# A change to a kernel

A Trainium2 kernel in raw Bass. Each change is traced through the code before it is run; then its result is given, and at the end why.

## The inputs

From the reference program:

~~~python
kernel_name = 'mk_recurrent_d2_jaxref_r8_f7e1cc'
~~~

The reference program's inputs, by name, type and shape:

~~~text
L0_attn_x: float32 [4, 256, 256]
L0_attn_Wq: float32 [256, 256]
L0_attn_Wk: float32 [256, 256]
L0_attn_Wv: float32 [256, 256]
L0_attn_Wo: float32 [256, 256]
L0_ffn_router_weight: float32 [16, 256]
L0_ffn_router_bias: float32 [16]
L0_ffn_gate_up_proj: float32 [16, 256, 512]
L0_ffn_gate_up_proj_bias: float32 [16, 512]
L0_ffn_down_proj: float32 [16, 256, 256]
L0_ffn_down_proj_bias: float32 [16, 256]
L1_attn_Wqk: float32 [256, 256]
L1_attn_bqk: float32 [256]
L1_attn_Wv: float32 [256, 256]
L1_attn_bv: float32 [256]
L1_attn_Wu: float32 [256, 256]
L1_attn_bu: float32 [256]
L1_attn_Wo: float32 [256, 256]
L1_attn_bo: float32 [256]
L1_attn_ln_g: float32 [256]
L1_attn_ln_b: float32 [256]
L1_ffn_router_w: float32 [256, 32]
L1_ffn_w_gate: float32 [32, 256, 96]
L1_ffn_w_up: float32 [32, 256, 96]
L1_ffn_w_down: float32 [32, 96, 256]
L1_ffn_ws_gate: float32 [256, 512]
L1_ffn_ws_up: float32 [256, 512]
L1_ffn_ws_down: float32 [512, 256]
~~~

## The kernel

This version passes the check below. Parts that the changes do not touch are left out, as marked.

~~~python
import concourse.bass as bass
from concourse import mybir
from contextlib import ExitStack
P = 128
D = 256
KD = D // P
TOK = 1024
NTT = TOK // P
TOPK = 4
HEADS, DH = 16, 16
BATCH, SEQ = 4, 256
HALF = 8
MASKED = 1.0e30
E0, F0 = 16, 256
E1, F1 = 32, 96
SH = 512
LIMIT, ALPHA = 7.0, 1.702
EPS = 1e-5
PARTS = 2.0 ** 15
HALF_ROWS = P // 2
# ... lines 21 to 23 left out
NT0, NT1 = tiles_needed(E0, P), tiles_needed(E1, HALF_ROWS)
C_ID, C_IOTA, C_TOK, C_MASK, C_TRI, C_BD, C_PMOD, C_PART, C_HALF, C_END = (0, 128, 256, 264, 520, 648, 776, 777, 778, 779)
# ... lines 26 to 39 left out
    for w, scale in ((0, -np.float32(DH) ** -0.5), (1, np.float32(1.0))):
# ... lines 41 to 46 left out
def build_program(nc, x, consts, wqkv0, wo0, wr0, rb0, gub0, dnb0, gu0, dn0,
# ... lines 48 to 51 left out
    with ctx:
# ... lines 53 to 57 left out
        ys_dram = [nc.dram_tensor(f"sorted_rows{n}", (nt * P, D), f32, kind="Internal").ap()
                   for n, nt in ((0, NT0), (1, NT1))]
        cst = sb("cst", [P, C_END])
        ident = cst[:, C_ID:C_ID + P]
# ... lines 62 to 73 left out
        big = sb("experts", [P, E0 * KD * 2 * F0 + E0 * KD * D])
# ... lines 75 to 77 left out
        gw = big[:, 0:4 * KD * 2 * F0].rearrange("p (s n) -> p s n", s=4)
        gu1_sb, dn1_sb = big[:, 0:GU1], big[0:F1, GU0:]
# ... lines 80 to 88 left out
        wo0_sb = sb("wo0", [P, KD, D])
# ... lines 90 to 92 left out
        bias_bf = sb("bias_bf", [P, 2 * F0 + D], bf16)
        gub_bf, dnb_bf = bias_bf[0:96, 0:2 * F0], bias_bf[:, 2 * F0:]
        xr = sb("xr", [P, NTT, D])
        xn = sb("xn", [P, NTT, D])
        att = sb("att", [P, 8192])
        til = sb("til", [P, 5120])
# ... lines 99 to 102 left out
        heads_qk = [big[:, at:at + 4096].rearrange("p (w q t) -> p w q t", w=2, q=4) for at in (4096, 8192)]
# ... lines 104 to 107 left out
        kvb = til[:, 0:512].rearrange("p (s g n) -> p s g n", s=2, g=2)
        xnT1 = att[:, 6144:8192].rearrange("p (k t) -> p k t", k=KD)
        rows1 = att[:, 0:6144].rearrange("p (w t n) -> p w t n", w=3, t=NTT)
        q1T = xn[:, :, :].rearrange("p t n -> p (t n)").rearrange("p (g t) -> p g t", g=2)
        xg = til[:, 0:1024].rearrange("p (s n) -> p s n", s=4)
        xgT = til[:, 1024:1536].rearrange("p (s k t) -> p s k t", s=2, k=KD)
        gbuf = til[:, 1536:2048].rearrange("p (s n) -> p s n", s=2)
        ubuf = til[:, 2048:2560].rearrange("p (s n) -> p s n", s=2)
# ... lines 116 to 123 stand in the diff
        shg = big[:, 6144:10240].rearrange("p (h m t) -> p h m t", h=2, m=4)
        shs = til[:, 2048:3072].rearrange("p (s t) -> p s t", s=2)
        a1T = til[:, 3072:3584].rearrange("p (s k t) -> p s k t", s=2, k=KD)
        fbuf = til[:, 3584:4096].rearrange("p (s n) -> p s n", s=2)
        fsig = til[:, 512:1536].rearrange("p (s n) -> p s n", s=4)
# ... lines 129 to 132 left out
        bmat = til[:, 2048:3072].bitcast(fp16).rearrange("p (i h n j) -> p i h n j", i=NTT, h=2, j=2)
        eqt = til[:, 3072:4096].bitcast(fp16).rearrange("p (i h n j) -> p i h n j", i=NTT, h=2, j=2)
# ... lines 135 to 137 left out
        ftanh, fsil, oTs = (rou[:, at:at + 512].rearrange("p (t n) -> p t n", t=2) for at in (2048, 2560, 3072))
# ... lines 139 to 144 left out
        wt_full, wt_rest = (rou[:, at:at + P].rearrange("p (t e) -> p t e", t=NTT) for at in (1024, 1152))
# ... lines 146 to 169 left out
        texi = sb("texi", [P, P], i32)
        selc = sb("selc", [96, NT0], bf16)
        bcol = sb("bcol", [P, 4, NT0])
# ... lines 173 to 175 left out
        wtile = sb("wtile", [P, NT1])
# ... lines 177 to 185 left out
        ps = ctx.enter_context(nc.psum_tensor("ps", [P, 8, 512], f32))
# ... lines 187 to 200 left out
        class Layer:
            def __init__(self, n):
# ... lines 203 to 208 left out
                self.xn_stored = sem(f"xn_stored{n}")
                self.xT_done = sem(f"xnT_done{n}")
# ... lines 211 to 216 left out
                self.wide_read = sem(f"wide_read{n}")
# ... lines 218 to 223 left out
                self.lists = sem(f"lists_owners_weights{n}")
                self.xg_full = [sem(f"gathered{n}_{j}") for j in range(4)]
                self.xgT_done = sem(f"gathered_turned{n}")
                self.xgT_ready = sem(f"xgT_ready{n}")
                self.gu_done = sem(f"gate_up_done{n}")
                if n == 0:
                    self.w_full = [sem(f"gate_up_weights_{j}") for j in range(4)]
                    self.bcol_done = sem("bias_columns_picked")
                    self.g_ready = sem("gate_ready")
                    self.u_ready = sem("up_ready")
                else:
                    self.gu_copied = sem("second_gate_up_copied")
                    self.dn_copied = sem("second_down_copied")
                    self.hT_done = sem("hidden_turned")
                    self.hT_ready = sem("hT_ready")
                self.sig_ready = sem(f"sigmoid_ready{n}")
                if n == 0:
                    self.h1_ready = sem("half_gated")
                self.h_ready = sem(f"hidden_ready{n}")
                self.y_done = sem(f"down_done{n}")
                self.y_ready = sem(f"weighted_ready{n}")
# ... lines 245 to 270 left out
            if v > 0:
                eng.wait_ge(s, v)
        def run_steps(total, body, stages):
            for u in range(min(lag for lag, _, _ in stages), total + max(lag for lag, _, _ in stages)):
                for lag, every, work in stages:
# ... lines 276 to 287 stand in the diff
            return (2, 3, 4, 4)[p] if s.n else (2, 3, 6, 7)[p]
        def pairs(s, i):
            return wbs[i][:, 0:12 * s.NT].rearrange("p (h n j) -> p h n j", h=2, j=2)
        def narrow_bank(s, i):
            return 5 + i % 2 if s.n else 4 + i % 2
        MIXED = (("up", 0), ("up", 1), ("keys", 0), ("up", 2), ("keys", 1), ("queries", 0), ("up", 3), ("keys", 2),
                 ("queries", 1), ("up", 4), ("keys", 3), ("queries", 2), ("up", 5), ("queries", 3))
# ... lines 295 to 303 left out
        def _(sp):
# ... lines 305 to 322 left out
            def store_xn(s):
                for i in range(NTT):
                    sp.wait_ge(s.xn_ready, i + 1)
                    sp.dma_start(xn_dram[s.n][i * P:(i + 1) * P, :], xn[:, i, :]).then_inc(s.xn_stored, 16)
            now = [sp.alloc_register(f"weights_of{j}") for j in range(4)]
# ... lines 328 to 330 left out
            def tile_weight(t):
                if t == 0:
                    sp.wait_ge(L[0].lists, 2)
# ... lines 334 to 336 left out
                if t >= 4:
                    sp.wait_ge(L[0].gu_done, t - 3)
                sp.dma_start(gw[:, t % 4, :], gu0[:, bass.ds(e, 1), :].rearrange("p o n -> p (o n)")).then_inc(L[0].w_full[t % 4], 16)
            def store_tiles(s):
                rows = ys_dram[s.n].rearrange("(t p) d -> t p d", p=P)
                def store(t, j):
                    sp.wait_ge(s.y_ready, t + 1)
                    sp.dma_start(rows[t], ybuf[:, j, :]).then_inc(s.y_stored[j], 16)
# ... lines 345 to 359 left out
            sp.wait_ge(L[0].gu_done, 1)
            sp.dma_start(wo0_sb[:, :, :], wo0).then_inc(s_small1, 16)
# ... lines 362 to 367 left out
            sp.wait_ge(L[0].y_done, NT0)
            def gate_up_columns(c):
                e = slice(c * 4, c * 4 + 4)
                sp.dma_start(gu1_sb.rearrange("p (e n) -> p e n", e=E1)[:, e, :], gu1[:, e, :]).then_inc(s_w1, 16)
            def down_rows(c):
                e = slice(c * 4, c * 4 + 4)
                sp.dma_start(dn1_sb.rearrange("p (e n) -> p e n", e=E1)[:, e, :], dn1[:, e, :]).then_inc(s_w1, 16)
# ... lines 375 to 397 left out
        def _(po):
# ... lines 399 to 429 left out
            def rotate(i):
                at = slice(i % 2 * P, (i % 2 + 1) * P)
# ... lines 432 to 440 left out
            def gate_row(i):
# ... lines 442 to 445 left out
                po.tensor_tensor(shift1[i // 4][:, i % 4, :], u1r[:, i, :], lnb_sb[:, :], ALU.mult).then_inc(s_rows, 1)
                po.wait_ge(s_rows, 2 * i + 1)
                po.tensor_tensor(u1r[:, i, :], u1r[:, i, :], lng_sb, ALU.mult).then_inc(s_rows, 1)
# ... lines 449 to 455 left out
            def gather_back(s):
                po.wait_ge(s.wexp_out, 2 + BATCH)
                for b in range(BATCH):
                    for r in range(2):
                        for half, rows in ((0, fsum), (1, fsum2)):
                            for i in (2 * b, 2 * b + 1):
                                k = 2 * r + half
                                ge(po, s_four[i % 2 * 2 + half], 32 * b + 16 * r)
                                po.indirect_dma_start(rows[:, i, :], None, ys_dram[s.n],
                                                      bass.IndirectOffsetOnAxis(ap=slotu[s.n][:, i * TOPK + k:i * TOPK + k + 1], axis=0),
                                                      compute_op=ALU.add if r or half else ALU.bypass).then_inc(s_four[i % 2 * 2 + half], 16)
            def tiles_stored(s):
                for j in range(4):
                    po.wait_ge(s.y_stored[j], 16 * ((s.NT - j + 3) // 4))
            link(po.memset(bias_f[:, :], 0.0))
            po.wait_ge(s_cst, 16)
            po.tensor_scalar(iota_m[:, :, :], iota.unsqueeze(2).broadcast_to([P, P, 2]), -63.5, None, ALU.add).then_inc(s_tab, 1)
            po.tensor_scalar(iota_t[:, :, :], iota[:, 0:P // 2].unsqueeze(2).broadcast_to([P, P // 2, 2]), float(P), None, ALU.mult).then_inc(s_tab, 1)
# ... lines 474 to 490 left out
        def _(ac):
            ac.wait_ge(s_dve, 1)
            ac.activation(rstd[:, 0:1], ones_e[:, 0:1], ACT.Sqrt)
            def turned(s, i):
                ac.wait_ge(s.xT_done, i + 1)
                ac.activation(s.xnT[:, :, i * P:(i + 1) * P],
                              ps[:, i % 2, 0:D].rearrange("p (k t) -> p k t", k=KD), ACT.Copy).then_inc(s.xnT_ready, 1)
            def narrow(s, i):
                ac.wait_ge(s.nar_done, i + 1)
                to = v_rows[:, i, :] if s.n == 0 else u1r[:, i, :]
                ac.activation(to, ps[:, narrow_bank(s, i), 0:D], ACT.Copy).then_inc(s.nar_read, 1)
            def wide(s, i):
                ac.wait_ge(s.wide_done, i + 1)
                if s.n == 0:
                    ac.activation(qkT[:, i // 4, i % 4 // 2, i % 2, :], ps[:, 4 + i % 4, :], ACT.Copy).then_inc(s.wide_read, 1)
                else:
                    ac.activation(rows1[:, 0:2, i, :], ps[:, 4 + i % 4, :].rearrange("p (w n) -> p w n", w=2), ACT.Copy)\
                      .then_inc(s.wide_read, 1)
# ... lines 509 to 511 left out
            def turn_and_project(s):
                if s.n == 0:
                    for i in range(NTT):
# ... lines 515 to 518 left out
                        ac.dma_start(xn_dram[0][i * P:(i + 1) * P, :], xn[:, i, :]).then_inc(s.xn_stored, 16)
# ... lines 520 to 532 left out
                for upto in columns:
                    for i in upto:
                        ac.wait_ge(s.eq_ready, i + 1)
                        ac.activation(bmat[:, i, :, 0:s.NT, :], eqt[:, i, :, 0:s.NT, :], ACT.Copy, scale=tokid[:, i:i + 1]).then_inc(s.b_ready, 1)
# ... lines 537 to 542 left out
                ac.activation(ahead[:, :], ones_e[:, 0:1], (ACT.Sigmoid, ACT.Silu)[s.n])
                for i in range(copied, NTT - 1):
                    wide(s, i)
            def value_columns(i):
                if i % 4 == 0:
                    ac.wait_ge(s_vst, (2, 8)[i // 4])
                ac.activation(vst[:, i, :, 0:DH], v_rows[:, i, :].rearrange("p (h d) -> p h d", d=DH), ACT.Copy).then_inc(s_vst, 1)
            def tiles(s):
                def turn(t, j):
                    ac.wait_ge(s.xgT_done, t + 1)
                    if t >= 2:
# ... lines 554 to 577 stand in the diff
                    if s.n == 0 and t == NT0 - 3:
                        ac.activation(ahead[:, :], ones_e[:, 0:1], ACT.Exp)
                def place_heads(t, j):
                    if 15 <= t < 26 or 27 <= t < 38:
                        half, k = t // 27, t - (15, 27)[t // 27]
                        if k == 0:
# ... lines 584 to 586 left out
                def bias_rows(t, j):
                    if t == 14:
                        ac.wait_ge(s.rank_done, 4 + NTT)
                        ac.activation(wt_turned, ps[:, 4, :].bitcast(bf16), ACT.Copy).then_inc(s.wexp_out, 1)
                    if t in (17, 19, 21, 23):
                        b = (t - 17) // 2
                        ac.wait_ge(s.rank_done, 5 + NTT + b)
                        ac.activation(fsum2[:, 2 * b:2 * b + 2, :], ps[:, 5 - b % 2, :].rearrange("p (t n) -> p t n", t=2), ACT.Copy)\
                          .then_inc(s.wexp_out, 1)
                def row_silu(i, j):
                    ac.wait_ge(s_z, i * 3 + 3)
                    vu = rows1[:, 1:3, i, :]
                    ac.activation(vu, vu, ACT.Silu).then_inc(s_e, 1)
                if s.n == 1:
                    ac.wait_ge(s.xn_stored, 16 * NTT)
                def last_wide(t, j):
                    if t == 0:
                        wide(s, NTT - 1)
# ... lines 605 to 611 stand in the diff
                def work(p, j):
                    h = 2 * p + half
                    ac.wait_ge(s_mx, h * 2 + 2)
                    for tt, cols in ((0, slice(0, P)), (1, slice(P, 3 * P))):
                        ins = ac.activation(pr[h % len(pr)][:, cols], pr[h % len(pr)][:, cols], ACT.Exp,
                                            bias=mxs[:, h % len(pr), tt:tt + 1], scale=-1.0)
                    ins.then_inc(s_exp, 1)
                return work
            def probs_turned_act(p, j):
# ... lines 621 to 623 left out
                ac.activation(prT[2 * p % 8 + 1], ps[:, 5, 0:3 * P], ACT.Copy).then_inc(s_pTa, 1)
            def attended(n, j):
# ... lines 626 to 628 left out
                ac.activation(otb[:, n % 2 * SEQ:(n % 2 + 1) * SEQ], ps[:, 6, n % 2 * SEQ:(n % 2 + 1) * SEQ], ACT.Copy).then_inc(s_otr, 1)
            def turned0(n, j):
                ac.wait_ge(s_oT, n + 1)
                ac.activation(oTs[:, n % 2, :], ps[:, 7, 0:SEQ], ACT.Copy).then_inc(s_oTr, 1)
            def gate_tanh(b, j):
                ac.wait_ge(s_sum, b + 1)
                ac.activation(ftanh, fsum[:, 2 * b:2 * b + 2, :], ACT.Tanh, scale=0.5).then_inc(s_fe, 1)
            def turned_rows(*tiles):
                return lambda n, j: [turned(L[1], i) for i in tiles]
# ... lines 638 to 646 left out
            def shared(n):
# ... lines 648 to 650 left out
                ac.activation(shs[:, n % 2, :], ps[:, n % 2, :], ACT.Silu).then_inc(s_shsig, 1)
# ... lines 652 to 671 left out
            for i in range(NTT):
# ... lines 673 to 680 left out
                ac.activation(fsig[:, i % 4, :], f1r[:, i, :], ACT.Silu).then_inc(L[1].fsig_ready, 1)
        @block.tensor
        def _(pe):
            now = [pe.alloc_register(f"expert_now{j}") for j in range(4)]
            before = [pe.alloc_register(f"expert_before{j}") for j in range(4)]
            def turn(s, i):
# ... lines 687 to 691 left out
                mm.then_inc(s.xT_done, 1)
# ... lines 693 to 711 left out
            def wide(s, i, parts=range(KD)):
# ... lines 713 to 718 left out
                else:
                    pe.wait_ge(s.wide_read, i - 3)
# ... lines 721 to 744 left out
            def place_weights(s, i):
                if i == 0:
                    pe.wait_ge(s.wide_read, NTT)
# ... lines 748 to 752 left out
            def tile_experts(s):
                pe.wait_ge(s.ab_ready, NTT + 1)
                pe.matmul(ps[:, 3, 384:384 + P], texcol[:, :].broadcast_to([P, P]), ident, start=True, stop=True).then_inc(s.rank_done, 1)
# ... lines 756 to 823 left out
            def tiles(s):
                pe.wait_ge(s.lists, 2)
                if s.n == 1:
                    pe.wait_ge(s_w1, 256)
                    pe.wait_ge(s_tab1, 80)
                gu, dn = gu1_sb, (dn0_sb, dn1_sb)[s.n]
                def experts(g, j):
                    if g > 0:
# ... lines 832 to 837 stand in the diff
                        pe.wait_ge(s.xgT_ready, t - 1)
                    for k in range(KD):
                        mm = pe.transpose(ps[:, j % 2, k * P:(k + 1) * P], xg[:, j, k * P:(k + 1) * P], ident)
# ... lines 841 to 896 stand in the diff
                        pe.wait_ge(s.ab_ready, 2 * NTT + 2)
                        for i in range(NTT):
                            mm = pe.transpose(ps[:, 4, :].bitcast(bf16)[:, i * P:(i + 1) * P], wt_parts[:, i, :, :, :].rearrange("p g u e -> p (g u e)"), ident_bf)
                        mm.then_inc(s.rank_done, 1)
                    if t in (17, 19, 21, 23):
                        b = (t - 17) // 2
                        if b == 0:
                            pe.wait_ge(s_bias, 176)
                        pe.wait_ge(s.wexp_out, 2 + max(b - 1, 0))
                        for tt in range(2):
                            i = 2 * b + tt
# ... lines 908 to 914 stand in the diff
                        wide(s, NTT - 1)
                    if t == 1 and s.n == 0:
                        pe.wait_ge(s.wide_read, 6)
                        pe.wait_ge(s_bsp, 1)
                        for m in range(4):
                            mm = pe.matmul(ps[:, 5, m * NT0:(m + 1) * NT0], gub_bf[:, m * P:(m + 1) * P], selc[:, :], start=True, stop=True)
                        mm.then_inc(s.bcol_done, 1)
                if s.n == 0:
                    def first_heads(t, j):
                        if t == NT0 - 1:
# ... lines 925 to 931 stand in the diff
                    pe.wait_ge(L[0].xgT_ready, NT0)
                    pe.wait_ge(L[0].u_ready, NT0)
                if n == 8:
                    pe.wait_ge(s_heads[1], 16 * 32)
                if n >= 1:
                    pe.wait_ge(s_mx, 8 * n)
                at = n // 4 % 2 * SEQ
                for tt, cols in ((0, slice(0, P)), (1, slice(P, 3 * P))):
                    for r in range(4):
                        rows = slice(32 * r, 32 * r + DH)
                        mm = pe.matmul(ps[:, r, cols], heads_qk[n // 8][rows, 0, n % 4, at + tt * P:at + (tt + 1) * P],
                                       heads_qk[n // 8][rows, 1, n % 4, at:at + (tt + 1) * P], start=True, stop=True)
# ... lines 944 to 961 left out
            def attend(n, j):
                if n == 0:
                    pe.wait_ge(L[0].y_ready, NT0)
# ... lines 965 to 993 left out
            def project0(tt):
                def work(b, j):
# ... lines 996 to 1003 left out
            def rows_ahead(turns, routers):
                def work(n, j):
# ... lines 1006 to 1036 left out
            def keys_values(b):
                if b == 0:
                    pe.wait_ge(L[1].y_ready, NT1)
# ... lines 1040 to 1091 left out
        def _(ve):
            chain = [0]
            second = [[ve.alloc_register(f"second_expert{n}_{j}") for j in range(4)] for n in range(2)]
# ... lines 1095 to 1113 left out
            def picks(s, p):
                E = s.E
# ... lines 1116 to 1132 left out
            def marks(s, p):
                E, two = s.E, slice(2 * p, 2 * p + 2)
# ... lines 1135 to 1139 left out
                with nc.allow_low_precision("zeros and ones: a token's four experts differ"):
                    link(ve.tensor_tensor(halves, ohp[:, :, 0:2, :], ohp[:, :, 2:4, :], ALU.add))
                    ve.tensor_tensor(mcnt[:, 0:NTT * E].rearrange("p (t e) -> p t e", e=E)[:, two, :],
                                     halves[:, :, 0, :], halves[:, :, 1, :], ALU.add).then_inc(s.m_ready, 1)
# ... lines 1144 to 1146 left out
            def route(s):
                E, NT = s.E, s.NT
# ... lines 1149 to 1171 left out
                for i in range(NTT):
                    ve.tensor_tensor(eqt[:, i, :, 0:NT, :], iota_t[:, 0:NT, :].unsqueeze(1).broadcast_to([P, 2, NT, 2]),
                                     tile16[:, i, :, :].unsqueeze(2).broadcast_to([P, 2, NT, 2]), ALU.is_equal).then_inc(s.eq_ready, 1)
# ... lines 1175 to 1178 left out
                ve.tensor_scalar(texcol[:, :], texcol[:, :], float(E - 1), None, ALU.min).then_inc(s.ab_ready, 1)
                ve.tensor_scalar(slotu[s.n][:, :], slotf[:, :], 63.5, None, ALU.add).then_inc(s_dve, 1)
# ... lines 1181 to 1183 left out
                ve.scalar_tensor_tensor(out=gidx[:, 0:NT], in0=ps[:, 2, 0:NT], scalar=-1.0, in1=wtile[:, 0:NT], op0=ALU.add, op1=ALU.add)\
                  .then_inc(s.lists, 1)
# ... lines 1186 to 1189 left out
                ins.then_inc(s.lists, 1)
# ... lines 1191 to 1205 left out
            def weight_parts():
                w = wtop[:, :, :].rearrange("p t (h j) -> p t h j", j=2)
                rest = tile0[:, :].rearrange("p (t h j) -> p t h j", h=2, j=2)
                with nc.allow_low_precision("the weights in three parts of fp16, exact to fp32"):
                    link(ve.tensor_scalar(wq[:, :, :, 0, :], w, PARTS, None, ALU.mult))
                    link(ve.scalar_tensor_tensor(out=rest, in0=w, scalar=PARTS, in1=wq[:, :, :, 0, :], op0=ALU.mult, op1=ALU.subtract))
                    link(ve.tensor_copy(wq[:, :, :, 1, :], rest))
                    link(ve.tensor_tensor(wq[:, :, :, 2, :], rest, wq[:, :, :, 1, :], ALU.subtract))
            def bias_weights(t, j):
                chosen = ohs[0][:, 0:NTT * TOPK * E0].rearrange("p (t k e) -> p t k e", t=NTT, e=E0)
                if t == 10:
                    link(ve.tensor_tensor(wt_prod, chosen, wtop[:, :, :].unsqueeze(3).broadcast_to([P, NTT, TOPK, E0]), ALU.mult))
                    ve.tensor_copy(ident_bf, ident)
                if t == 11:
                    link(ve.tensor_reduce(wt_full, wt_prod.rearrange("p t k e -> p t e k"), AX.X, ALU.add))
                if t == 12:
                    with nc.allow_low_precision("the weights in three parts of bf16, exact to fp32"):
                        link(ve.tensor_copy(wt_parts[:, :, 0:3, 0, :], wt_full.unsqueeze(2).broadcast_to([P, NTT, 3, E0])))
                        link(ve.tensor_tensor(wt_rest, wt_full, wt_parts[:, :, 0, 0, :], ALU.subtract))
                if t == 13:
                    with nc.allow_low_precision("the weights in three parts of bf16, exact to fp32"):
# ... lines 1227 to 1229 left out
            def weights(s):
                NT = s.NT
                def weight_columns(i):
                    for h in range(2):
                        ins = ve.tensor_tensor(pairs(s, i)[:, h, :, :].rearrange("p (a t) j -> p a t j", a=3),
                                               eqt[:, i, h, 0:NT, :].unsqueeze(1).broadcast_to([P, 3, NT, 2]),
# ... lines 1236 to 1244 stand in the diff
                return work
            def tiles(s):
                F = s.F
                def bias_columns(t, j):
                    if t == 0:
                        ve.wait_ge(s.bcol_done, 1)
                        picked = ps[:, 5, 0:4 * NT0].rearrange("p (m t) -> p m t", m=4)
                        ve.tensor_copy(bcol[:, 0:2, :], picked[:, 0:2, :])
# ... lines 1253 to 1300 stand in the diff
                            ve.wait_ge(s_small1, 48)
                            ve.wait_ge(s.wide_read, NTT)
                            ve.wait_ge(s.nar_read, NTT)
                        row = rows1[:, w, i, :]
                        ve.tensor_tensor(row, row, b768_sb[:, w * D:(w + 1) * D], ALU.add).then_inc(s_z, 1)
                    return work
# ... lines 1307 to 1314 stand in the diff
            rows_normal(L[0], 0, 4, 1)
            variances(L[0], 1)
            rows_normal(L[0], 4, NTT, 2)
            ve.wait_ge(s_cst, 16)
            ve.tensor_copy(tri_bf[:, :], cst[:, C_TRI:C_TRI + P]).then_inc(s_cbf, 1)
            route(L[0])
            tiles(L[0])
            def smallest(p, j):
                for h in (2 * p, 2 * p + 1):
# ... lines 1324 to 1326 left out
                    for tt, cols in ((0, slice(0, P)), (1, slice(P, 3 * P))):
                        ve.tensor_tensor_reduce(out=pr[h % len(pr)][:, cols], in0=ps[:, h % 4, cols], in1=maskz[:, (1 - tt) * P:2 * P],
                                                scale=1.0, scalar=3.0e38, op0=ALU.add, op1=ALU.min,
# ... lines 1330 to 1335 left out
            def scale_rows(n, j):
# ... lines 1337 to 1340 left out
                ve.tensor_tensor(ost.rearrange("p t (h d) -> p t h d", d=DH), o[:, :, :, 0:DH],
                                 rec[:, :, :].unsqueeze(3).broadcast_to([P, 2, HALF, DH]), ALU.mult).then_inc(s_on, 1)
            def row_sums(b, j):
                for c in range(4):
                    ve.wait_ge(s_four[c], 32 * (b + 1))
                rows = slice(2 * b, 2 * b + 2)
                ve.tensor_tensor(fsum[:, rows, :], fsum[:, rows, :], fsum2[:, rows, :], ALU.add).then_inc(s_sum, 1)
            def gate0(b, j):
                ve.wait_ge(s_fe, b + 1)
                ve.scalar_tensor_tensor(out=fsil, in0=ftanh, scalar=1.0, in1=fsum[:, 2 * b:2 * b + 2, :], op0=ALU.add, op1=ALU.mult).then_inc(s_sil, 1)
            def residual(b, j):
                ve.wait_ge(s_sil, b + 1)
                ve.wait_ge(s_wo, b + 1)
                ve.scalar_tensor_tensor(out=fsil, in0=fsil, scalar=0.5, in1=ps[:, 7, :].rearrange("p (t n) -> p t n", t=2),
                                        op0=ALU.mult, op1=ALU.mult).then_inc(s_s, 1)
            def add_residual(b, j):
                ve.wait_ge(s_s, b + 1)
                rows = xr[:, bass.ds(b * 2, 2), :]
                ve.tensor_tensor(rows, rows, fsil, ALU.add).then_inc(s_x1, 1)
            def row_stats(b, j):
                ve.wait_ge(s_x1, b + 1)
                for tt in range(2):
                    ve.bn_stats(bnst[:, bass.ds(b * 2 + tt, 1), :].rearrange("p o n -> p (o n)"),
                                xr[:, bass.ds(b * 2 + tt, 1), :].rearrange("p o n -> p (o n)")).then_inc(s_x1n, 1)
            def row_moments(n):
# ... lines 1366 to 1370 left out
                ve.tensor_scalar(sd[:, t0:t1], mv[:, t0:t1, 1], EPS, None, ALU.add).then_inc(L[1].ve_ready, 1)
# ... lines 1372 to 1391 left out
            def elu(b):
# ... lines 1393 to 1395 left out
                ve.scalar_tensor_tensor(out=q1r[:, two, :], in0=q1r[:, two, :], scalar=0.0, in1=qexp[:, two, :],
                                        op0=ALU.max, op1=ALU.add).then_inc(s_row1, 1)
            def shared(n):
                ve.wait_ge(s_shsig, n + 1)
                ve.tensor_tensor(shg[:, n // 4, n % 4, :], shs[:, n % 2, :], ps[:, 2 + n % 2, :], ALU.mult).then_inc(s_shr, 1)
            def combine(i):
# ... lines 1402 to 1404 left out
                ve.tensor_tensor(f1r[:, i, :], four[:, 0, :], four[:, 1, :], ALU.add).then_inc(s_f1, 1)
            elu(0)
            elu(1)
            for what, n in MIXED:
# ... lines 1409 to 1414 left out
                elif what == "keys":
# ... lines 1416 to 1418 left out
                    ve.tensor_tensor(kvb[:, n % 2, :, :], ps[:, 6 + n % 2, 0:D].rearrange("p (g n) -> p g n", g=2),
                                     bdiag.unsqueeze(1).broadcast_to([P, 2, P]), ALU.mult).then_inc(s_kvr, 1)
# ... lines 1421 to 1442 left out
                done["scale", i] = mark(ve.tensor_tensor(a1r[:, i, :], a1r[:, i, :], u1r[:, i, :], ALU.mult))
# ... lines 1444 to 1475 left out
def kernel(**inputs):
# ... lines 1477 to 1480 left out
    def rows(w):
        return np.ascontiguousarray(w.reshape(-1, P, w.shape[-1]).transpose(1, 0, 2))
    def experts(w):
# ... lines 1484 to 1517 left out
~~~

## The check

Each version is built for the chip and then run in the instruction-level simulator with its race detector on. The run must end, and the outputs must be finite and agree with the reference within bounds. A version can fail by a data race, a semaphore race, a deadlock, NaN or inf, wrong values, a read of memory that it has not written, or a refusal by the build. The simulator fills memory that was never written with NaN and refuses most reads of bytes that still belong to an earlier tile.

## Change 1, to the kernel above

~~~diff
--- before.py
+++ after.py
@@ -116,8 +116,13 @@
         sig = til[:, 2560:3072].rearrange("p (s n) -> p s n", s=2)
         hT = til[:, 3584:4096].rearrange("p (s k t) -> p s k t", s=2, k=KD)
         ybuf = til[:, 4096:5120].rearrange("p (s n) -> p s n", s=4)
-        gu_second = [bias_bf[:, :].bitcast(f32), til[:, 1536:1920]]
-        dn_second = [wo0_sb[0:F1, n, :] for n in range(2)]
+        xgT1 = til[:, 1024:2048].rearrange("p (s c k t) -> p s c k t", s=2, c=2, k=KD)
+        rows_h = til[:, 2048:2560].rearrange("p (s c n) -> p s c n", s=2, c=2)
+        sig1 = til[:, 2560:3072].rearrange("p (s c n) -> p s c n", s=2, c=2)
+        hT1 = til[0:F1, 3584:4096].rearrange("p (s c t) -> p s c t", s=2, c=2)
+        xn_free = xn[:, :, :].rearrange("p t n -> p (t n)")
+        gu_second = [xn_free[:, n * 384:(n + 1) * 384] for n in range(4)]
+        dn_second = [wo0_sb[0:F1, n, :] for n in range(2)] + [xn_free[0:F1, 1536 + n * D:1536 + (n + 1) * D] for n in range(2)]
         pr = [til[:, 384 * n:384 * (n + 1)] for n in range(6)]
         prT = [til[:, 384 * n:384 * (n + 1)] for n in range(6, 9)] + [big[:, 14336 + 384 * n:14336 + 384 * (n + 1)] for n in range(5)]
         otb = til[:, 3584:4096]
@@ -276,12 +281,12 @@
                     v = u - lag
                     if v % every == 0 and 0 <= v < total:
                         work(v // every, v // every % (body // every))
-        def run_tiles(s, stages, rows=()):
-            body = 8 if s.n else 4
+        def run_tiles(s, stages):
             def slot4(work):
                 return lambda t, j: work(t, t % 4)
-            tile_stages = [(lag, every, slot4(work)) for lag, every, work in stages]
-            run_steps(s.NT, body, tile_stages + (list(rows) if s.n else []))
+            run_steps(s.NT, 4, [(lag, every, slot4(work)) for lag, every, work in stages])
+        def run_double_tiles(stages):
+            run_steps(NT1 // 2, NT1 // 2, stages)
         def run_pairs(stages):
             run_steps(BATCH * HEADS // 2, BATCH * HEADS // 2, stages)
         def logits_bank(s, p):
@@ -554,24 +559,33 @@
                         ac.wait_ge(s.gu_done, t - 1)
                     ac.activation(xgT[:, j % 2, :, :], ps[:, j % 2, 0:D].rearrange("p (k t) -> p k t", k=KD), ACT.Copy)\
                       .then_inc(s.xgT_ready, 1)
+                def turn_two(p, j):
+                    ac.wait_ge(s.xgT_done, 2 * p + 2)
+                    if p >= 2:
+                        ac.wait_ge(s.gu_done, 2 * p - 2)
+                    ac.activation(xgT1[:, p % 2, :, :, :], ps[:, p % 2, :].rearrange("p (c k t) -> p c k t", c=2, k=KD), ACT.Copy)\
+                      .then_inc(s.xgT_ready, 1)
                 def gate(t, j):
-                    if s.n == 0:
-                        ac.wait_ge(s.g_ready, t + 1)
-                        ac.activation(sig[:, j % 2, 0:s.F], gbuf[:, j % 2, :], ACT.Sigmoid, scale=ALPHA)\
-                          .then_inc(s.sig_ready, 1)
-                    else:
-                        ac.wait_ge(s.gu_done, t + 1)
-                        if t >= 2:
-                            ac.wait_ge(s.h_ready, t - 1)
-                        ac.activation(sig[:, j % 2, 0:s.F], ps[:, 2 + j % 2, 0:s.F], ACT.Silu)\
-                          .then_inc(s.sig_ready, 1)
+                    ac.wait_ge(s.g_ready, t + 1)
+                    ac.activation(sig[:, j % 2, 0:s.F], gbuf[:, j % 2, :], ACT.Sigmoid, scale=ALPHA)\
+                      .then_inc(s.sig_ready, 1)
+                def gate_two(p, j):
+                    ac.wait_ge(s.gu_done, 2 * p + 2)
+                    if p >= 2:
+                        ac.wait_ge(s.h_ready, p - 1)
+                    ac.activation(sig1[:, p % 2, :, 0:F1], ps[:, 2 + p % 2, 0:4 * F1].rearrange("p (c n) -> p c n", c=2)[:, :, 0:F1], ACT.Silu)\
+                      .then_inc(s.sig_ready, 1)
+                def weigh_two(p, j):
+                    for t in (2 * p, 2 * p + 1):
+                        weigh(t, t % 4)
                 def weigh(t, j):
-                    ac.wait_ge(s.y_done, t + 1)
+                    ac.wait_ge(s.y_done, t + 1 if s.n == 0 else t // 2 * 2 + 2)
                     if t >= 4:
                         ac.wait_ge(s.y_stored[j], (t - j) * 4)
                     if t == 0:
                         ac.wait_ge(s.lists, 3)
-                    ac.activation(ybuf[:, j, :], ps[:, 6 + j % 2, 0:D], ACT.Copy, scale=wtile[:, t:t + 1])\
+                    y = ps[:, 6 + t % 2, 0:D] if s.n == 0 else ps[:, 6 + t // 2 % 2, t % 2 * D:(t % 2 + 1) * D]
+                    ac.activation(ybuf[:, j, :], y, ACT.Copy, scale=wtile[:, t:t + 1])\
                       .then_inc(s.y_ready, 1)
                     if s.n == 0 and (34 <= t < 38 or t >= NT0 - 4):
                         value_columns(t - 34 if t < 38 else t - (NT0 - 8))
@@ -605,7 +619,7 @@
                 if s.n == 0:
                     run_tiles(s, [(0, 1, turn), (0, 1, last_wide), (4, 1, weigh), (1, 1, gate), (1, 1, place_heads), (2, 1, bias_rows)])
                 else:
-                    run_tiles(s, [(0, 1, turn), (0, 1, last_wide), (4, 1, weigh), (1, 1, gate)], [(3, 6, row_silu)])
+                    run_double_tiles([(0, 1, turn_two), (0, 1, last_wide), (1, 1, gate_two), (2, 1, weigh_two), (3, 3, row_silu)])
             turn_and_project(L[0])
             tiles(L[0])
             def probs(half):
@@ -832,6 +846,60 @@
                         for a, b in zip(before, now):
                             pe.reg_mov(a, b)
                     pe.load(now, texi[0:1, g * 4:g * 4 + 4])
+                def experts_of_four(g, j):
+                    pe.load((now, before)[g % 2], texi[0:1, g * 4:g * 4 + 4])
+                def expert(t):
+                    return pe.snap((now, before)[t // 4 % 2][t % 4], min_val=0, max_val=s.E - 1)
+                def turn_two(p, j):
+                    if p >= 2:
+                        pe.wait_ge(s.xgT_ready, p - 1)
+                    for c in range(2):
+                        t = 2 * p + c
+                        pe.wait_ge(s.xg_full[t % 4], (t // 4 + 1) * 16)
+                        for k in range(KD):
+                            mm = pe.transpose(ps[:, p % 2, c * D + k * P:c * D + (k + 1) * P], xg[:, t % 4, k * P:(k + 1) * P], ident)
+                        mm.then_inc(s.xgT_done, 1)
+                def up_two(p, j):
+                    if p >= 2:
+                        pe.wait_ge(s.h_ready, p - 1)
+                    pe.wait_ge(s.xgT_ready, p + 1)
+                    w = 2 * F1
+                    for c in range(2):
+                        t = 2 * p + c
+                        at = slice(c * w, (c + 1) * w)
+                        pe.wait_ge(s.gu_copied, t + 1)
+                        e = expert(t)
+                        for k in range(KD):
+                            pe.matmul(ps[0:HALF_ROWS, 2 + p % 2, at], xgT1[:, p % 2, c, k, 0:HALF_ROWS], gu[:, bass.ds(e * (KD * w) + k * w, w)],
+                                      start=(k == 0), stop=(k == KD - 1))
+                            mm = pe.matmul(ps[HALF_ROWS:P, 2 + p % 2, at], xgT1[:, p % 2, c, k, HALF_ROWS:P], gu_second[t % 4][:, k * w:(k + 1) * w],
+                                           start=(k == 0), stop=(k == KD - 1))
+                        mm.then_inc(s.gu_done, 1)
+                def turn_h_two(p, j):
+                    if p == 0:
+                        pe.wait_ge(s.wide_read, NTT)
+                    pe.wait_ge(s.h_ready, p + 1)
+                    if p >= 2:
+                        pe.wait_ge(s.hT_ready, p - 1)
+                    for c in range(2):
+                        mm = pe.transpose(ps[0:F1, 4 + p % 2, c * P:(c + 1) * P], rows_h[:, p % 2, c, 0:F1], ident)
+                    mm.then_inc(s.hT_done, 1)
+                def down_two(p, j):
+                    if p >= 2:
+                        pe.wait_ge(s.y_ready, 2 * p - 2)
+                    if p == 1:
+                        pe.wait_ge(s.lists, 3)
+                    pe.wait_ge(s.hT_ready, p + 1)
+                    for c in range(2):
+                        t = 2 * p + c
+                        at = slice(c * D, (c + 1) * D)
+                        pe.wait_ge(s.dn_copied, t + 1)
+                        e = expert(t)
+                        pe.matmul(ps[0:HALF_ROWS, 6 + p % 2, at], hT1[:, p % 2, c, 0:HALF_ROWS], dn[0:F1, bass.ds(e * D, D)],
+                                  start=True, stop=True)
+                        mm = pe.matmul(ps[HALF_ROWS:P, 6 + p % 2, at], hT1[:, p % 2, c, HALF_ROWS:P], dn_second[t % 4],
+                                       start=True, stop=True)
+                        mm.then_inc(s.y_done, 1)
                 def turn(t, j):
                     pe.wait_ge(s.xg_full[j], (t + (4 - j)) * 4)
                     if t >= 2:
@@ -841,56 +909,30 @@
                     mm.then_inc(s.xgT_done, 1)
                 def up(t, j):
                     if t >= 2:
-                        pe.wait_ge(s.u_ready if s.n == 0 else s.h_ready, t - 1)
+                        pe.wait_ge(s.u_ready, t - 1)
                     b0, w = 2 + j % 2, 2 * s.F
                     pe.wait_ge(s.xgT_ready, t + 1)
-                    if s.n == 0:
-                        pe.wait_ge(s.w_full[j], (t + (4 - j)) * 4)
-                        for m in range(4):
-                            for k in range(KD):
-                                mm = pe.matmul(ps[:, b0, m * P:(m + 1) * P], gw[:, j, k * w + m * P:k * w + (m + 1) * P],
-                                               xgT[:, j % 2, k, :], start=(k == 0), stop=(k == KD - 1))
-                    else:
-                        pe.wait_ge(s.gu_copied, t + 1)
-                        e = pe.snap(now[j], min_val=0, max_val=s.E - 1)
+                    pe.wait_ge(s.w_full[j], (t + (4 - j)) * 4)
+                    for m in range(4):
                         for k in range(KD):
-                            pe.matmul(ps[0:HALF_ROWS, b0, 0:w], xgT[:, j % 2, k, 0:HALF_ROWS], gu[:, bass.ds(e * (KD * w) + k * w, w)],
-                                      start=(k == 0), stop=(k == KD - 1))
-                            mm = pe.matmul(ps[HALF_ROWS:P, b0, 0:w], xgT[:, j % 2, k, HALF_ROWS:P], gu_second[j % 2][:, k * w:(k + 1) * w],
-                                           start=(k == 0), stop=(k == KD - 1))
+                            mm = pe.matmul(ps[:, b0, m * P:(m + 1) * P], gw[:, j, k * w + m * P:k * w + (m + 1) * P],
+                                           xgT[:, j % 2, k, :], start=(k == 0), stop=(k == KD - 1))
                     mm.then_inc(s.gu_done, 1)
-                def turn_h(t, j):
+                def down(t, j):
                     if t == 0:
-                        pe.wait_ge(s.wide_read, NTT)
-                    pe.wait_ge(s.h_ready, t + 1)
-                    if t >= 2:
-                        pe.wait_ge(s.hT_ready, t - 1)
-                    for k in range(s.KF):
-                        mm = pe.transpose(ps[0:s.FP, 4 + j % 2, k * P:(k + 1) * P], ubuf[:, j % 2, k * s.FP:(k + 1) * s.FP], ident)
-                    mm.then_inc(s.hT_done, 1)
-                def down(t, j):
-                    if t == 0 and s.n == 0:
                         pe.wait_ge(s.wide_read, NTT)
                     if t >= 2:
                         pe.wait_ge(s.y_ready, t - 1)
                     if t == 1:
                         pe.wait_ge(s.lists, 3)
-                    if t == 0 and s.n == 0:
+                    if t == 0:
                         pe.wait_ge(s_dn0, 80)
-                    pe.wait_ge(s.h_ready if s.n == 0 else s.hT_ready, t + 1)
-                    if s.n == 1:
-                        pe.wait_ge(s.dn_copied, t + 1)
+                    pe.wait_ge(s.h_ready, t + 1)
                     e = pe.snap((now if j == 0 else before)[j], min_val=0, max_val=s.E - 1)
-                    if s.n == 0:
-                        for k in range(s.KF):
-                            mm = pe.matmul(ps[:, 6 + j % 2, 0:D], hT[0:s.FP, j % 2, k, :],
-                                           dn[0:s.FP, bass.ds(e * (s.KF * D) + k * D, D)],
-                                           start=(k == 0), stop=(k == s.KF - 1))
-                    else:
-                        pe.matmul(ps[0:HALF_ROWS, 6 + j % 2, 0:D], hT[0:F1, j % 2, 0, 0:HALF_ROWS], dn[0:F1, bass.ds(e * D, D)],
-                                  start=True, stop=True)
-                        mm = pe.matmul(ps[HALF_ROWS:P, 6 + j % 2, 0:D], hT[0:F1, j % 2, 0, HALF_ROWS:P], dn_second[j % 2],
-                                       start=True, stop=True)
+                    for k in range(s.KF):
+                        mm = pe.matmul(ps[:, 6 + j % 2, 0:D], hT[0:s.FP, j % 2, k, :],
+                                       dn[0:s.FP, bass.ds(e * (s.KF * D) + k * D, D)],
+                                       start=(k == 0), stop=(k == s.KF - 1))
                     mm.then_inc(s.y_done, 1)
                 def bias_rows(t, j):
                     if t == 14:
@@ -908,7 +950,7 @@
                             mm = pe.matmul(ps[:, 5 - b % 2, tt * D:(tt + 1) * D], wt_turned[:, i * P:(i + 1) * P], dnb_bf, start=True, stop=True)
                         mm.then_inc(s.rank_done, 1)
                 def weights(t, j):
-                    for i in (((0, 1, 2), (3, 4), (5, 6, 7), ()), ((0, 1, 2, 3), (4, 5), (6, 7), ()))[s.n][t] if t < 4 else ():
+                    for i in (((0, 1, 2), (3, 4), (5, 6, 7), ()), ((0, 1, 2, 3), (4, 5, 6, 7), (), ()))[s.n][t] if t < 4 else ():
                         place_weights(s, i)
                 def begin(t, j):
                     if t == 0:
@@ -925,7 +967,8 @@
                             scores(0, 0)
                     run_tiles(s, [(1, 1, up), (0, 1, turn), (0, 4, experts), (0, 1, begin), (1, 1, weights), (1, 1, bias_rows), (3, 1, first_heads), (3, 1, down)])
                 else:
-                    run_tiles(s, [(0, 1, turn), (0, 1, begin), (1, 1, up), (1, 1, weights), (0, 4, experts), (2, 1, turn_h), (3, 1, down)])
+                    run_double_tiles([(0, 1, turn_two), (0, 1, begin), (2, 1, turn_h_two), (0, 2, experts_of_four), (1, 1, up_two), (1, 1, weights),
+                                      (2, 1, down_two)])
             def scores(n, j):
                 if n == 0:
                     pe.wait_ge(s_heads[0], 16 * 32)
@@ -1236,9 +1279,9 @@
                                                wq[:, i, h, :, :].unsqueeze(2).broadcast_to([P, 3, NT, 2]), ALU.mult)
                     ins.then_inc(s.ab_ready, 1)
                 def work(t, j):
-                    for i in ((range(6), (6, 7), ()), (range(4), (4, 5), (6, 7)))[s.n][t] if t < 3 else ():
+                    for i in ((range(6), (6, 7), ()), (range(4), (4, 5, 6, 7), ()))[s.n][t] if t < 3 else ():
                         weight_columns(i)
-                    if t == 3:
+                    if t == (3, 2)[s.n]:
                         ve.wait_ge(s.rank_done, 3 + NTT)
                         link(ve.tensor_reduce(wtile[:, 0:NT], ps[:, 7, D:D + 3 * NT].rearrange("p (a t) -> p t a", a=3), AX.X, ALU.add))
                         ve.tensor_scalar(wtile[:, 0:NT], wtile[:, 0:NT], 1.0 / PARTS, None, ALU.mult).then_inc(s.lists, 1)
@@ -1253,48 +1296,51 @@
                         link(ve.tensor_scalar(bcol[:, 2:4, :], picked[:, 2:4, :], 1.0, None, ALU.add))
                 def gate(t, j):
                     ve.wait_ge(s.gu_done, t + 1)
-                    if s.n == 0:
-                        gu = ps[:, 2 + j % 2, :].rearrange("p (m t) -> p m t", m=4)
-                        g2, u2 = (a[:, j % 2, :].rearrange("p (m t) -> p m t", m=2) for a in (gbuf, ubuf))
-                        ve.tensor_scalar(g2[:, 0, :], gu[:, 0, :], bcol[:, 0, t:t + 1], LIMIT, ALU.add, ALU.min)
-                        ve.tensor_scalar(g2[:, 1, :], gu[:, 1, :], bcol[:, 1, t:t + 1], LIMIT, ALU.add, ALU.min).then_inc(s.g_ready, 1)
-                        ve.tensor_scalar(u2[:, 0, :], gu[:, 2, :], bcol[:, 2, t:t + 1], LIMIT + 1.0, ALU.add, ALU.min)
-                        ve.tensor_scalar(u2[:, 1, :], gu[:, 3, :], bcol[:, 3, t:t + 1], LIMIT + 1.0, ALU.add, ALU.min).then_inc(s.u_ready, 1)
-                        ve.wait_ge(s.u_ready, t + 1)
-                        ve.scalar_tensor_tensor(out=ubuf[:, j % 2, :], in0=ubuf[:, j % 2, :], scalar=1.0 - LIMIT, in1=gbuf[:, j % 2, :],
-                                                op0=ALU.max, op1=ALU.mult).then_inc(s.h1_ready, 1)
-                        ve.wait_ge(s.h1_ready, t + 1)
-                        ve.wait_ge(s.sig_ready, t + 1)
-                        if t >= 2:
-                            ve.wait_ge(s.y_done, t - 1)
-                        ve.tensor_tensor(hT[:, j % 2, :, :], ubuf[:, j % 2, :].rearrange("p (m t) -> p m t", m=2),
-                                         sig[:, j % 2, :].rearrange("p (m t) -> p m t", m=2), ALU.mult).then_inc(s.h_ready, 1)
-                    else:
-                        ve.wait_ge(s.sig_ready, t + 1)
-                        if t >= 2:
-                            ve.wait_ge(s.hT_done, t - 1)
-                        ve.tensor_tensor(ubuf[:, j % 2, 0:F], sig[:, j % 2, 0:F], ps[:, 2 + j % 2, F:2 * F], ALU.mult).then_inc(s.h_ready, 1)
-                def copy_gate_up(t, j):
-                    if t == 0:
+                    gu = ps[:, 2 + j % 2, :].rearrange("p (m t) -> p m t", m=4)
+                    g2, u2 = (a[:, j % 2, :].rearrange("p (m t) -> p m t", m=2) for a in (gbuf, ubuf))
+                    ve.tensor_scalar(g2[:, 0, :], gu[:, 0, :], bcol[:, 0, t:t + 1], LIMIT, ALU.add, ALU.min)
+                    ve.tensor_scalar(g2[:, 1, :], gu[:, 1, :], bcol[:, 1, t:t + 1], LIMIT, ALU.add, ALU.min).then_inc(s.g_ready, 1)
+                    ve.tensor_scalar(u2[:, 0, :], gu[:, 2, :], bcol[:, 2, t:t + 1], LIMIT + 1.0, ALU.add, ALU.min)
+                    ve.tensor_scalar(u2[:, 1, :], gu[:, 3, :], bcol[:, 3, t:t + 1], LIMIT + 1.0, ALU.add, ALU.min).then_inc(s.u_ready, 1)
+                    ve.wait_ge(s.u_ready, t + 1)
+                    ve.scalar_tensor_tensor(out=ubuf[:, j % 2, :], in0=ubuf[:, j % 2, :], scalar=1.0 - LIMIT, in1=gbuf[:, j % 2, :],
+                                            op0=ALU.max, op1=ALU.mult).then_inc(s.h1_ready, 1)
+                    ve.wait_ge(s.h1_ready, t + 1)
+                    ve.wait_ge(s.sig_ready, t + 1)
+                    if t >= 2:
+                        ve.wait_ge(s.y_done, t - 1)
+                    ve.tensor_tensor(hT[:, j % 2, :, :], ubuf[:, j % 2, :].rearrange("p (m t) -> p m t", m=2),
+                                     sig[:, j % 2, :].rearrange("p (m t) -> p m t", m=2), ALU.mult).then_inc(s.h_ready, 1)
+                def gate_two(p, j):
+                    ve.wait_ge(s.sig_ready, p + 1)
+                    if p >= 2:
+                        ve.wait_ge(s.hT_done, p - 1)
+                    ve.tensor_tensor(rows_h[:, p % 2, :, 0:F], sig1[:, p % 2, :, 0:F],
+                                     ps[:, 2 + p % 2, 0:4 * F].rearrange("p (c n) -> p c n", c=2)[:, :, F:2 * F], ALU.mult).then_inc(s.h_ready, 1)
+                def copy_gate_up(p, j):
+                    if p == 0:
                         ve.wait_ge(s_w1, 256)
                         ve.wait_ge(s.lists, 2)
-                    if t >= 2:
-                        ve.wait_ge(s.gu_done, t - 1)
-                    if j == 0:
-                        ve.load(second[t // 4 % 2], texi[0:1, HALF_ROWS + t:HALF_ROWS + t + 4])
-                    e = ve.snap(second[t // 4 % 2][j], min_val=0, max_val=s.E - 1)
-                    ve.tensor_copy(gu_second[t % 2], gu1_sb[:, bass.ds(e * (KD * 2 * F), KD * 2 * F)]).then_inc(s.gu_copied, 1)
-                def copy_down(t, j):
-                    if t >= 2:
-                        ve.wait_ge(s.y_done, t - 1)
-                    e = ve.snap(second[t // 4 % 2][j], min_val=0, max_val=s.E - 1)
-                    ve.tensor_copy(dn_second[t % 2], dn1_sb[:, bass.ds(e * D, D)]).then_inc(s.dn_copied, 1)
-                def turned(t, j):
-                    ve.wait_ge(s.hT_done, t + 1)
-                    if t >= 2:
-                        ve.wait_ge(s.y_done, t - 1)
-                    ve.tensor_copy(hT[0:s.FP, j % 2, 0:s.KF, :],
-                                   ps[0:s.FP, 4 + j % 2, 0:s.KF * P].rearrange("p (k t) -> p k t", t=P)).then_inc(s.hT_ready, 1)
+                        ve.wait_ge(s.xT_done, NTT)
+                        ve.wait_ge(s.xn_stored, 16 * NTT)
+                    if p % 2 == 0:
+                        ve.load(second[p // 2 % 2], texi[0:1, HALF_ROWS + 2 * p:HALF_ROWS + 2 * p + 4])
+                    for t in (2 * p, 2 * p + 1):
+                        if t >= 4:
+                            ve.wait_ge(s.gu_done, t - 3)
+                        e = ve.snap(second[t // 4 % 2][t % 4], min_val=0, max_val=s.E - 1)
+                        ve.tensor_copy(gu_second[t % 4], gu1_sb[:, bass.ds(e * (KD * 2 * F), KD * 2 * F)]).then_inc(s.gu_copied, 1)
+                def copy_down(p, j):
+                    for t in (2 * p, 2 * p + 1):
+                        if t >= 4:
+                            ve.wait_ge(s.y_done, t - 3)
+                        e = ve.snap(second[t // 4 % 2][t % 4], min_val=0, max_val=s.E - 1)
+                        ve.tensor_copy(dn_second[t % 4], dn1_sb[:, bass.ds(e * D, D)]).then_inc(s.dn_copied, 1)
+                def turned_two(p, j):
+                    ve.wait_ge(s.hT_done, p + 1)
+                    if p >= 2:
+                        ve.wait_ge(s.y_done, 2 * p - 2)
+                    ve.tensor_copy(hT1[:, p % 2, :, :], ps[0:F, 4 + p % 2, 0:2 * P].rearrange("p (c t) -> p c t", c=2)).then_inc(s.hT_ready, 1)
                 def row_bias(w):
                     def work(i, j):
                         if i == 0 and w == 0:
@@ -1307,8 +1353,8 @@
                 if s.n == 0:
                     run_tiles(s, [(1, 1, bias_columns), (1, 1, gate), (0, 1, weights(s)), (0, 1, bias_weights)])
                 else:
-                    run_tiles(s, [(-1, 1, copy_gate_up), (2, 1, turned), (1, 1, gate), (1, 1, copy_down), (0, 1, weights(s))],
-                              [(0, 6, row_bias(0)), (1, 6, row_bias(1)), (2, 6, row_bias(2))])
+                    run_double_tiles([(0, 1, copy_gate_up), (0, 1, weights(s)), (2, 1, turned_two), (1, 1, gate_two), (1, 1, copy_down),
+                                      (0, 3, row_bias(0)), (1, 3, row_bias(1)), (2, 3, row_bias(2))])
             link(ve.memset(ones_e[:, :], 1.0))
             ve.memset(ones_bf[:, :], 1.0).then_inc(s_cbf, 1)
             variances(L[0], 0)
~~~

### Trace

1. Hunks, in order.
- Views: `xgT1` is til 1024:2048, `rows_h` 2048:2560, `sig1` 2560:3072, `hT1` 3584:4096. `gu_second` has four slots in xn 0:1536; `dn_second` has two in `wo0_sb` and two in xn 1536:2048.
- `run_tiles` loses `rows`; `run_double_tiles` runs NT1//2 steps.
- ACT: `turn_two`, `gate_two`, `weigh_two`; banks 0-3, 6, 7; xgT_ready and sig_ready once per pair.
- PE: `turn_two`, `up_two`, `turn_h_two`, `down_two`, `experts_of_four`; banks 0-7; registers `now`/`before` alternate.
- PE and VE `weights`: layer 1 columns in two trips, `wtile` at trip 2.
- VE: `gate_two`, `copy_gate_up`, `copy_down`, `turned_two`; row_bias every 3 pairs.

2. Shapes. xgT1: 2·2·2·128 = 1024 columns, right for til 1024:2048. rows_h, sig1 and hT1: 2·2·128 = 512 each. A gate/up copy is KD·2·F = 384 columns, so four take 1536; two more of 256 end at 2048, which is NTT·D. `ps[:, p % 2, :]` as (c k t) is 2·2·128 = 512, one bank exactly. Up takes 2·192 = 384 columns, turn_h 256, down 512. No matmul crosses a bank. No SBUF is added.

3. Does the second tile's `start=True` destroy the first tile's sum in the shared bank? The Trainium skill's PSUM page says `first_mm` clears the written bits over the whole bank for the quadrants written, but not the data. In `up_two` the c=0 groups run k=0 and k=1 to their stop before c=1 starts. The two groups open together write partitions 0:64 and 64:128, which are different quadrants. In `down_two` every matmul is a complete group. Nothing accumulates after a clear.

4. Expert registers. `experts_of_four` runs at u even with g = u/2, into `now` for g even, `before` for g odd. At u=2, g=1 loads `before` for tiles 4..7; up_two(1) uses tiles 2,3 from `now`, and down_two(0) tiles 0,1 from `now`. At u=4, g=2 overwrites `now`; up_two(3) uses tiles 6,7 and down_two(2) tiles 4,5, all in `before`. At u=3, down_two(1) uses tiles 2,3, still in `now`. On VE, `second[p // 2 % 2]` is reloaded at p even while copy_down(p-1) uses the other set. The loaded index 64+2p equals 64+t. Both line up.

5. Transposes in. PE turn_two(p) rewrites bank p%2 after `pe.wait_ge(s.xgT_ready, p - 1)`, i.e. ACT's copy of pair p-2. ACT reads after xgT_done 2p+2. ACT overwrites slot p%2 after gu_done 2p-2, the last tile of pair p-2. For p=2 that is 2, reached by up_two(0). The xg_full count (t//4+1)·16 equals the old (t+4-j)·4. Closed.

6. Gate. ACT gate_two(p) waits gu_done 2p+2, and h_ready p-1 before reusing sig1. VE's gate_two has no wait on gu_done; is its PSUM read ordered? `ve.wait_ge(s.sig_ready, p + 1)` follows ACT's instruction, which itself waited for both tiles, and ACT's read of the bank is over by then. PE's up_two(p+2) waits h_ready p+1, after the VE read. No collision. rows_h is reused after hT_done p-1. The VE operation has one PSUM tensor input.

7. turn_h and down. turned_two(p) waits hT_done p+1 and, for the old hT1 slot, y_done 2p-2. turn_h_two(p) rewrites bank 4+p%2 after hT_ready p-1. down_two(p) rewrites bank 6+p%2 after y_ready 2p-2. weigh waits `t // 2 * 2 + 2`, so both tiles of a bank are complete before ACT reads it. At tile 0, PE's second matmul pair shares bank 6 with ACT's read; the wait of 2 closes that.

8. Bank 7 also holds place_weights' result at columns D:D+3NT, which down_two(1) now overwrites. VE reduces it at its step 2, then increments lists to 3. PE waits for lists 3 at p=1, in step 3. Could this block? VE at step 2 waits rank_done 11. PE places columns 4..7 in its step 2, needing before that h_ready 1 (VE step 1), xgT_ready 2 and gu_copied 4 (VE step 1), and ab_ready from VE step 1. down_two(0), which needs VE's turned_two(0), comes after `weights` in PE's list. No cycle.

9. Eqt is at til 3072:4096 and its tiles 4..7 lie at 3584:4096, under hT1. VE's last read of it is weight_columns(7) at step 1; turned_two(0) writes at step 2, after waiting for rank_done, which needs those columns. bmat under rows_h and sig1 has its visible use in building the lists; its readers are left out. Those til columns were in part already overwritten by the old layer-1 `ubuf` and `sig`.

10. Second-half weights. Slot t%4 is rewritten after gu_done t-3, the up of tile t-4; down slots after y_done t-3. PE waits gu_copied t+1 and dn_copied t+1. Old contents of xn: PE's turning is covered by `ve.wait_ge(s.xT_done, NTT)`, and the stores by xn_stored 128, which ACT already waits for at layer 1. The normalisation that wrote xn is covered by the same `xT_done` wait, since each turning waits for `xn_ready` first. Is anything else put in xn during these tiles? The printed alias is `q1T`; its writer is left out. The placement of `shift1`, `wbs` and other aliases is left out too. No printed line puts them there.

11. Steady state at step u. PE: up_two(u-1) needs gu_copied 2u (VE step u-1). turn_h_two(u-2) needs h_ready u-1 (VE step u-1). down_two(u-2) needs turned_two(u-2) in VE step u, preceded there by copy_gate_up(u), whose wait is gu_done 2u-2 (PE step u-1). VE gate_two(u-1) needs ACT's gate, which needs up_two(u-1), before down on PE. copy_down(u-1) waits y_done 2u-4, PE step u-1. ACT's turn_two(u) waits gu_done 2u-2. No wait points forward. At u=0, VE row_bias waits wide_read 8; ACT gets there after turn_two(0), which depends on PE and the gathers only.

12. Ends. tiles_needed is left out. The stage needs NT1 even; the group loads and the old loads of four suggest 48, giving 24 pairs. Row bias then has v = 0,3,..,21, eight rows, and row_silu(i) at step 3i+3 follows row_bias(2) at 3i+2. Last step: down_two(23) covers tiles 46, 47. The gathers and stores keep per-tile counts of xgT_done and y_ready, both of which still rise by one per tile. hT_done, hT_ready, h_ready and sig_ready now count pairs, and their printed layer-1 users do too.

13. Weighing. No printed line gives a fault. The riskiest new access is the VE copy into xn while stores or transposes may still read it, closed by `ve.wait_ge(s.xT_done, NTT)` and `ve.wait_ge(s.xn_stored, 16 * NTT)`. The remaining doubt is a hidden alias of xn or a hidden user of a per-pair count. The forecast is a pass.

Verdict before the run: it passes the check (chance of passing: 77 in 100).

### Result

The version passed the check. It also gave the right result on a Trainium2 chip.

## Why change 1 passed

A near version failed with a data race:

~~~text
PsumBankConflict: PSUM bank conflict (core 0): Activation READ(ps) and the earlier PE WRITE(ps) both use PSUM bank 6, partitions 0-31, and nothing orders them: the earlier instruction is PE instruction #1430 and engine Activation is only synchronized with PE instructions through #1429.
Prior Instruction I-5863 :  PE Matmult out=[dt.float32@ps_set+3328:[[4096, 64], [1, 256]]] in=[dt.float32@experts_set:R[PE_tmp_5861][[24576, 96], [1, 256]], dt.float32@til_set+3712:[[5120, 96], [1, 64]]] start_tensor_calc=True stop_tensor_calc=True tile_size=(128, 64) tile_position=(0, 0) 
[cut]
~~~

From that version to this one:

~~~diff
--- before.py
+++ after.py
@@ -580,5 +580,5 @@
                         weigh(t, t % 4)
                 def weigh(t, j):
-                    ac.wait_ge(s.y_done, t + 1)
+                    ac.wait_ge(s.y_done, t + 1 if s.n == 0 else t // 2 * 2 + 2)
                     if t >= 4:
                         ac.wait_ge(s.y_stored[j], (t - j) * 4)
~~~

The change puts two tiles' down outputs in one PSUM bank. `down_two` writes tile 2p to columns 0:256 and tile 2p+1 to 256:512 of `ps[..., 6 + p % 2, ...]`, with one `y_done` increment per tile. ACT's `weigh` reads each half.

Disjoint columns do not help. The Trainium skill's PSUM page makes bank and 32-partition quadrant the unit of collision between two engines, whatever the address. ACT may read tile 2p only after tile 2p+1's matmuls are done. The wait `t // 2 * 2 + 2` demands `y_done` 2 for tiles 0 and 1, 4 for tiles 2 and 3. In the other direction, `down_two` refills a bank only after `y_ready` 2p-2, both reads of pair p-2.

The near version waited for `t + 1`. Its message names a PE write at ps column 3328 = 6·512 + 256, reading til from 3712 = 3584 + 128: the c=1, first-half matmul of an even pair. ACT was synchronized only through PE #1429, and the write was #1430. The ACT access is likely the even tile's read in `weigh`; the message gives only that it is a read of `ps`, with its engine, bank and partitions. Before the change `6 + j % 2` gave neighbouring tiles different banks, so `t + 1` sufficed.

The trace in hindsight. The forecast was right. Step 7 decided it: it quoted `t // 2 * 2 + 2` and saw that tile 1's matmuls share bank 6 with ACT's read of tile 0. Step 13 nevertheless ranked the copies into xn as the riskiest access, while the near run broke at bank 6. Steps 9, 10 and 12 rested on left-out lines: bmat's readers, the other aliases and writers of xn, `tiles_needed` with its guessed 48, and the gathers' counts. The passing run shows that no hidden alias or per-pair count fails this check; it does not confirm the number 48.

To carry over. When a change packs two tiles' matmul outputs into one PSUM bank, check that each reader on another engine waits for the last write into that bank and quadrant, not just for its own tile's columns, unless the later write itself waits for that read.
